# A change to a kernel

A Trainium2 kernel in raw Bass. Each change is traced through the code before it is run; then its result is given, and at the end why.

## The inputs

From the reference program:

~~~python
kernel_name = 'mk_macaron_d1_jaxref_r4_401141'
_drawn_inputs = setup_inputs
def setup_inputs(seed: int=0):
    np.random.seed(seed)
    _w = jnp.asarray
    def _L0_attn_setup():
        import jax, jax.numpy as jnp
        import numpy as np
        B, L, D, H = (2, 512, 256, 16)
        d = D // H
        key = jax.random.key(seed)
        ks = jax.random.split(key, 6)
        X = jax.random.normal(ks[0], (B, L, D), dtype=jnp.float32)
        scale = 0.02
        Wq = scale * jax.random.normal(ks[1], (D, D), dtype=jnp.float32)
        Wk = scale * jax.random.normal(ks[2], (D, D), dtype=jnp.float32)
        Wv = scale * jax.random.normal(ks[3], (D, D), dtype=jnp.float32)
        Wc = scale * jax.random.normal(ks[4], (D, D), dtype=jnp.float32)
        Ltri = scale * jax.random.normal(ks[5], (H, d, d), dtype=jnp.float32)
        return {'X': X, 'Wq': Wq, 'Wk': Wk, 'Wv': Wv, 'Wc': Wc, 'Ltri': Ltri}
    _L0_attn_in = _L0_attn_setup()
    def _L0_ffn_setup():
        import math
        import jax, jax.numpy as jnp
        import numpy as np
        TOP_K = 2
        CAP_FACTOR = 1.25
        CLAMP = 10000.0
        key = jax.random.key(seed)
        k1, k2, k3, k4, k5 = jax.random.split(key, 5)
        B, S, D, F, E = (4, 512, 256, 1024, 8)
        std = 0.02
        return {'x': jax.random.normal(k1, (B, S, D), dtype=jnp.float32), 'Wr': jax.random.normal(k2, (D, E), dtype=jnp.float32) * std, 'W1': jax.random.normal(k3, (E, D, F), dtype=jnp.float32) * std, 'W3': jax.random.normal(k4, (E, D, F), dtype=jnp.float32) * std, 'W2': jax.random.normal(k5, (E, F, D), dtype=jnp.float32) * std}
    _L0_ffn_in = _L0_ffn_setup()
    _d = {'L0_attn_X': _L0_attn_in['X'], 'L0_attn_Wq': _L0_attn_in['Wq'], 'L0_attn_Wk': _L0_attn_in['Wk'], 'L0_attn_Wv': _L0_attn_in['Wv'], 'L0_attn_Wc': _L0_attn_in['Wc'], 'L0_attn_Ltri': _L0_attn_in['Ltri'], 'L0_ffn_Wr': _L0_ffn_in['Wr'], 'L0_ffn_W1': _L0_ffn_in['W1'], 'L0_ffn_W3': _L0_ffn_in['W3'], 'L0_ffn_W2': _L0_ffn_in['W2']}
    _x0 = _d['L0_attn_X']
    _d['L0_attn_X'] = jax.random.normal(jax.random.fold_in(jax.random.key(seed), 1), (4, 2048, 256), dtype=_x0.dtype)
    del _x0
    return _d
def setup_inputs(seed=0):
    import zlib
    import numpy as np
    out = dict(_drawn_inputs(seed))
    spreads = {}
    factors = {'L0_attn_Wq': 3.036,
     'L0_attn_Wk': 2.973,
     'L0_attn_Wv': 3.026,
     'L0_attn_Wc': 2.998,
     'L0_attn_Ltri': 4.086,
     'L0_ffn_Wr': 12.063,
     'L0_ffn_W1': 3.937,
     'L0_ffn_W3': 3.898,
     'L0_ffn_W2': 3.884}
    for name, (base, spread) in spreads.items():
        noise = np.random.default_rng([zlib.crc32(name.encode()), seed]).standard_normal(out[name].shape)
        drawn = base * np.exp(spread * noise) if base else spread * noise
        out[name] = jnp.asarray(drawn.astype(out[name].dtype))
    for name, factor in factors.items():
        out[name] = (out[name] * factor).astype(out[name].dtype)
    return out
~~~

## The kernel

This version passes the check below. Parts that the changes do not touch are left out, as marked.

~~~python
from contextlib import ExitStack
import concourse.bass as bass
from concourse import mybir
F32 = mybir.dt.float32
F32R = mybir.dt.float32r
BF16 = mybir.dt.bfloat16
F16 = mybir.dt.float16
I32 = mybir.dt.int32
U32 = mybir.dt.uint32
ALU = mybir.AluOpType
ACT = mybir.ActivationFunctionType
AX_X = mybir.AxisListType.X
# ... lines 13 to 18 left out
F = 1024
KF = F // P
# ... lines 21 to 24 left out
BIG, SMALL = 4, 3
UPE = CAP // P
MIN_UNITS, GAP = 13, 15
MAX_BIG, MAX_SMALL, MAX_TILES = 3, 4, 6
RESULTS = {SMALL: (0, 2, 1), BIG: (0, 2, 3, 1)}
TAIL = 2 * BIG
SLOTS = E * CAP
WCOLS = KD * 2 * F + KF * D
W2AT = KD * 2 * F
PIECES = 12
PIECE = WCOLS // PIECES
QUAD = 4
# ... lines 37 to 48 left out
EPS = 1e-5
# ... lines 50 to 58 left out
MG = 8
NCH = T // P
CB = 2048 // P
MGS = NCH // MG
MQ = MG // QUAD
# ... lines 64 to 72 left out
def mm3(pe, out, a, b, first, last):
    pe.matmul(out, a[0], b[0], start=first, stop=False)
    pe.matmul(out, a[0], b[1], start=False, stop=False)
    return pe.matmul(out, a[1], b[0], start=False, stop=last)
# ... lines 77 to 85 left out
def inverse_root(dve, y, seed, v):
    dve.tensor_scalar(seed, v.bitcast(I32), 1, None, ALU.logical_shift_right)
    dve.drain()
    dve.tensor_scalar(y.bitcast(I32), seed, -1.0, RSQRT_SEED, ALU.mult, ALU.add)
    dve.drain()
    for _ in range(3):
        s = seed.bitcast(F32)
        dve.tensor_tensor(s, y, y, ALU.mult)
        dve.drain()
        dve.scalar_tensor_tensor(s, s, -0.5, v, ALU.mult, ALU.mult)
        dve.drain()
        dve.scalar_tensor_tensor(y, s, 1.5, y, ALU.add, ALU.mult)
        dve.drain()
class Norm:
    def __init__(self, m, name, n):
        self.n = n
        self.stats = m.sb(name + "_stats", [P, n, 6])
        self.mv = m.sb(name + "_mv", [P, n, 2])
        self.var = m.sb(name + "_var", [P, n])
        self.rstd = m.sb(name + "_rstd", [P, n])
        self.seed = m.sb(name + "_seed", [P, n], I32)
# ... lines 107 to 120 stand in the diff
                                 ALU.mult, ALU.mult).then_inc(done, 1)
class Router:
    def __init__(self, m, k, n, rank_bank, table_bank, rank_at=0):
        self.k, self.table_bank, self.rank_bank, self.RANK_AT = k, table_bank, rank_bank, rank_at
        self.ring = n // QUAD
        self.lg = m.sb("r_lg", [P, n, E])
        self.rest = m.sb("r_rest", [P, n, E])
        self.same = m.sb("r_same", [P, n, E])
        self.key = m.sb("r_key", [P, n, E])
        self.top = m.sb("r_top", [P, n, TOPK])
        self.left = m.sb("r_left", [P, n, TOPK])
# ... lines 132 to 174 left out
    def choose_made(self, dve, raw):
        n = raw.shape[1]
        dve.tensor_scalar(self.lg[:, 0:n], raw, -CLAMP, CLAMP, ALU.max, ALU.min)
        self.choose_top(dve, n)
    def choose_scaled(self, dve, raw, rstd):
        n = raw.shape[1]
        dve.tensor_tensor(self.lg[:, 0:n], raw, rstd.unsqueeze(2).broadcast_to([P, n, E]), ALU.mult)
# ... lines 182 to 200 left out
    def choose_top(self, dve, n):
        dve.drain()
        self.first_of(dve, self.lg[:, 0:n], 0)
        dve.scalar_tensor_tensor(self.rest[:, 0:n], self.oh[:, 0:n, 0, :], -TAKEN, self.lg[:, 0:n], ALU.mult, ALU.add)
        dve.drain()
        self.first_of(dve, self.rest[:, 0:n], 1)
        dve.tensor_tensor(self.chosen[:, 0:n], self.oh[:, 0:n, 0, :], self.oh[:, 0:n, 1, :],
                          ALU.add).then_inc(self.chosen_ready, 1)
    def weigh(self, act, g, n):
        act.wait_ge(self.diff_ready, g + 1)
        act.activation(self.exp[:, 0:n], self.diff[:, 0:n], ACT.Exp).then_inc(self.exp_ready, 1)
# ... lines 212 to 223 left out
    def place_first(self, dve, g, n):
        oh, ohpos = self.oh[:, 0:n], self.ohpos[:, 0:n]
        dve.wait_ge(self.rank_made, g + 1)
        dve.tensor_tensor(self.pos[:, 0:n], self.rank_out(n),
                          self.k.region[:].unsqueeze(1).broadcast_to([P, n, E]), ALU.add).then_inc(self.rank_read, 1)
        dve.tensor_reduce(self.more[:], self.chosen[:, 0:n].rearrange("p c e -> p e c"), AX_X, ALU.add)
        dve.drain()
        dve.tensor_tensor(self.seen[:], self.seen[:], self.more[:], ALU.add).then_inc(self.seen_ready, 1)
        dve.tensor_tensor(ohpos, oh, self.pos[:, 0:n].unsqueeze(2).broadcast_to([P, n, TOPK, E]), ALU.mult)
        dve.wait_ge(self.exp_ready, g + 1)
        dve.tensor_scalar(self.den[:, 0:n], self.exp[:, 0:n], 1.0, 1e-12, ALU.add, ALU.add)
        dve.drain()
        dve.tensor_reduce(self.slotf[:, 0:n], ohpos, AX_X, ALU.add)
        dve.reciprocal(self.prob[:, 0:n, 0], self.den[:, 0:n])
        dve.drain()
    def place_rest(self, dve, b, q, rows):
# ... lines 240 to 242 left out
        dve.scalar_tensor_tensor(self.rank[:, 0:n], self.left[:, 0:n], float(CAP), self.slotf[:, 0:n], ALU.mult, ALU.add)
# ... lines 244 to 252 left out
        dve.tensor_tensor(self.colf[b][:, 0:n], col, self.drop[:, 0:n], ALU.add).then_inc(self.placed, 1)
# ... lines 254 to 256 left out
        dve.tensor_tensor(rows, self.gates[:, 0:n, 0, :], self.gates[:, 0:n, 1, :], ALU.add).then_inc(self.gated, 1)
# ... lines 258 to 267 left out
    def pick_cols(self, dve, g, b, q, i):
        dve.wait_ge(self.placed, g + 1)
        wait(dve, self.tabled, q + 1 - self.ring)
        for c in range(QUAD):
            code = self.k.code[:, q * QUAD + c:q * QUAD + c + 1]
            for j in range(TOPK):
                ins = dve.tensor_scalar(self.picked_col[:, self.ring_at(q) + c, j, :], self.k.steps[:],
                                        self.colf[b][:, i * QUAD + c, j:j + 1], code, ALU.is_equal, ALU.mult)
        ins.then_inc(self.cols_ready, 1)
    def tabulate(self, pe, q, first, last):
# ... lines 278 to 282 left out
        for c in range(QUAD):
            for j in range(TOPK):
                ins = pe.matmul(self.table_bank[:, 0:SCOLS], self.picked_row[:, self.ring_at(q) + c, j, :],
                                self.picked_col[:, self.ring_at(q) + c, j, :],
                                start=(first and c == 0 and j == 0), stop=(last and c == QUAD - 1 and j == TOPK - 1))
        ins.then_inc(self.tabled, 1)
    def read_table(self, dve, marks, token):
# ... lines 290 to 296 left out
        dve.scalar_tensor_tensor(token[:, 0:SCOLS], self.codes[:], -float(CODE), self.unfilled[:], ALU.add,
                                 ALU.add).then_inc(self.slots_ready, 1)
# ... lines 299 to 302 left out
    def read_counts(self, dve):
        dve.wait_ge(self.count_made, 1)
        dve.tensor_scalar(self.lg[:, 0, :], self.rank_bank[:, self.RANK_AT:self.RANK_AT + E], float(CAP), float(P - 1),
                          ALU.min, ALU.add).then_inc(self.count_read, 1)
    def tiles(self, dve, table):
# ... lines 308 to 320 left out
        dve.tensor_tensor(units, units, odd, ALU.add)
        dve.drain()
        dve.tensor_scalar(oddi, units, 3.0, -2.0, ALU.mult, ALU.add)
# ... lines 324 to 328 left out
        dve.scalar_tensor_tensor(units, odd, -3.0, units, ALU.mult, ALU.add)
        dve.tensor_scalar(table.small[:], odd, 1.0, None, ALU.add)
        dve.drain()
        dve.tensor_scalar(units, units, -6.0, 0.25, ALU.add, ALU.mult)
        dve.drain()
        dve.tensor_copy(table.big[:], units)
        dve.scalar_tensor_tensor(count, odd, 2.0, units, ALU.add, ALU.add)
        dve.drain()
        dve.tensor_tensor_scan(scan, count, zero, 0.0, ALU.add, ALU.add)
# ... lines 338 to 340 left out
class Ahead:
    def __init__(self, m):
        self.xrow = m.sb("xrow", [P, BIG, DX])
        self.rows_loaded = [m.sem(f"rows_loaded{i}") for i in range(2)]
        self.x_first = [m.sem(f"x1_first{i}") for i in range(MG // 2)]
        self.x_loaded = [m.sem(f"x1_loaded{b}") for b in range(3)]
    def gather(self, pool, xn, token, phase):
        for sub in range(BIG):
            pool.indirect_dma_start(
                self.xrow[:, sub, :], None, xn, bass.IndirectOffsetOnAxis(ap=token[:, sub:sub + 1], axis=0),
                bounds_check=ROWS - 1, oob_is_err=True).then_inc(self.rows_loaded[phase], 16)
    def load_x1(self, sp, x1, x1_g):
        for i in range(MG // 2):
            sp.dma_start(x1[:, 0, 2 * i:2 * i + 2], x1_g[0][:, 2 * i:2 * i + 2]).then_inc(self.x_first[i], 16)
# ... lines 355 to 359 left out
class Setup:
# ... lines 361 to 422 left out
    def numbers(self, dve):
        k = self.k
        dve.wait_ge(self.masks0, 1)
        dve.tensor_scalar(k.experts_left[:], k.expert_i[:], -1.0, float(E), ALU.mult, ALU.add)
        dve.tensor_copy(k.region[:], k.region_i[:])
        dve.tensor_copy(k.steps[:], k.steps_i[:])
        dve.tensor_scalar(k.token[:], k.token[:], float(CODE), None, ALU.add)
        dve.tensor_scalar(k.spare_code[:], k.spare[:, 0:BIG], float(CODE), None, ALU.add)
# ... lines 431 to 492 left out
def load_expert(sp, w, e, raw, raw_loaded):
    w1, w3, w2 = w
    pick = (lambda t: t[e]) if isinstance(e, int) else (lambda t: t[bass.ds(e, 1)].rearrange("o a b -> (o a) b"))
    for q in range(PIECES):
        if q * PIECE < W2AT:
            kk, col = divmod(q * PIECE, 2 * F)
            src = pick(w1 if col < F else w3)[kk * P:(kk + 1) * P, col % F:col % F + PIECE]
            dst = piece(raw, q)
        else:
            row = (q * PIECE - W2AT) // D * P
            src = pick(w2)[row:row + PIECE // D * P, :].rearrange("(k p) d -> p k d", p=P)
            dst = piece(raw, q).rearrange("p (k d) -> p k d", d=D)
        sp.dma_start(dst, src).then_inc(raw_loaded[q], 16)
def wait_raw(eng, raw_loaded, n, q=None):
    if q is None:
        for q in range(PIECES):
            eng.wait_ge(raw_loaded[q], 16 * (n + 1))
    else:
        eng.wait_ge(raw_loaded[q], 16 * (n + 1))
def route_phase(nc, k, attention, x_in, xn_out, x1_out, out, slot_token, w, slot_a, raw, raw_loaded, ahead,
                tiles_out):
    with ExitStack() as ctx:
# ... lines 515 to 520 left out
        turn_banks = [m.ps(f"turn{i}") for i in range(2)]
# ... lines 522 to 536 left out
        w_low = m.sem("w_low")
# ... lines 538 to 541 left out
        x_g, x1_g, xn_g = (t[0:T, :].rearrange("(g c p) d -> g p c d", p=P, c=NB) for t in (x_in, x1_out, xn_out))
        def slot(b):
            return (b + 1) % RING
        def loads(b):
            return b // RING + (b % RING != 0)
        def chunks(g):
            return GROUPS[g][1] * NB
        def pair(g, p):
            return GROUPS[g][0] * NB // 2 + p
        def quad(g, i):
            return GROUPS[g][0] * NB // QUAD + i
        def quads(g):
# ... lines 554 to 560 stand in the diff
                    sp.dma_start(xin[:, slot(b)], x_g[b]).then_inc(x_loaded[slot(b)], 16)
                def next_load(b):
                    sp.wait_ge(xn_ready, NB // 2 * (b + 1))
                    load(b + RING)
                def store(b):
                    sp.dma_start(xn_g[b], xn[:, slot(b)]).then_inc(xn_stored[slot(b)], 16)
                for i in range(NB // 2):
                    sp.dma_start(xin[:, slot(0), 2 * i:2 * i + 2], x_g[0][:, 2 * i:2 * i + 2]).then_inc(x_first[i], 16)
                sp.wait_ge(wr_blank, 1)
                su.load_router(sp)
                load(1)
                load(2)
                su.load(sp)
                load(3)
                for g, (b, n) in enumerate(GROUPS):
                    for i in range(n):
                        if b + i + RING < BLOCKS:
                            next_load(b + i)
                    if g == 1:
                        load_expert(sp, w, 0, raw, raw_loaded)
# ... lines 581 to 588 stand in the diff
            def _(act):
                def norm_pair(g, p):
                    if p == 0:
                        act.wait_ge(n_ready, g + 1)
                    b = GROUPS[g][0] + 2 * p // NB
                    if 2 * p % NB == 0:
                        wait(act, xn_stored[slot(b)], 16 * (b // RING))
                    for c in (2 * p, 2 * p + 1):
                        ins = act.activation(at(xn, g, c)[:, 0:D], at(xin, g, c), ACT.Identity,
                                             scale=norm[g % 2].rstd[:, c:c + 1], bias=norm[g % 2].shift[:, c:c + 1])
                    ins.then_inc(xn_ready, 1)
                def keep_xnT(g, p):
# ... lines 601 to 616 left out
                def high_w(q):
                    wait_raw(act, raw_loaded, 0, q)
                    act.activation(piece(slot_a[:, 0], q), piece(raw, q), ACT.Copy).then_inc(w_high, 1)
# ... lines 620 to 636 left out
                for g in range(GR):
                    if g + 1 < GR:
                        front(g + 1, lambda: r.weigh(act, g, chunks(g)))
                    else:
                        r.weigh(act, g, chunks(g))
# ... lines 642 to 650 left out
            @block.vector
            def _(dve):
# ... lines 653 to 668 left out
                def low_w(q):
                    dve.wait_ge(w_high, q + 1)
                    dve.tensor_tensor(piece(slot_a[:, 1], q), piece(raw, q), piece(slot_a[:, 0], q).bitcast(F32),
                                      ALU.subtract).then_inc(w_low, 1)
# ... lines 673 to 684 left out
                for g in range(GR):
# ... lines 686 to 692 left out
                    for i in quads(g):
                        r.pick_cols(dve, g, g % 2, quad(g, i), i)
# ... lines 695 to 701 left out
                for q in range(LOW_BY_POOL, PIECES):
                    low_w(q)
                r.tiles(dve, tiles_out)
            @block.gpsimd
            def _(pool):
                su.make_masks(pool)
                pool.wait_ge(su.marks, 1)
                for g in range(GR - 1):
                    for i in quads(g):
                        r.pick_rows(pool, g, g % 2, quad(g, i), i)
                    if g >= 1:
                        for q in range(2 * g - 2, 2 * g):
                            pool.wait_ge(w_high, q + 1)
                            pool.tensor_tensor(piece(slot_a[:, 1], q), piece(raw, q), piece(slot_a[:, 0], q).bitcast(F32),
                                               ALU.subtract).then_inc(w_low, 1)
                pool.wait_ge(cleared, 16 * 3)
                for i in range(RING):
                    pool.wait_ge(xn_stored[i], 16 * (BLOCKS // RING))
                pool.wait_ge(r.slots_ready, 1)
                ahead.gather(pool, xn_out, slot_token, 0)
            @block.tensor
            def _(pe):
                def turn(g, p):
                    n = pair(g, p)
                    pe.wait_ge(xn_ready, n + 1)
                    wait(pe, xnT_ready, n - 1)
                    bank = turn_banks[n % 2]
                    for c in range(2):
                        for h in range(KD):
                            to = (h * 2 + c) * P
                            ins = pe.transpose(bank[:, to:to + P], at(xn, g, 2 * p + c)[:, h * P:(h + 1) * P], k.ident[:])
                    ins.then_inc(turned, 1)
                def logits(g, i):
                    q = quad(g, i)
# ... lines 736 to 752 left out
                def front(g):
                    pairs = chunks(g) // 2
                    for p in range(pairs):
                        turn(g, p)
# ... lines 757 to 793 left out
def expert_phase(nc, k, name, phase, xn, acc, slot_token, w, slot_a, raw, raw_loaded, ahead, table, loaded):
    with ExitStack() as ctx:
# ... lines 796 to 810 left out
        h = [m.sb("h_hi", [P, KF, WIDE], F32R), m.sb("h_lo", [P, KF, WIDE], F32R)]
# ... lines 812 to 828 left out
        y_made = m.sem("y_made")
# ... lines 830 to 834 left out
        w_low = m.sem("w_low")
        WORDS = 16 * BIG
        def counts(eng, e):
            return (eng.value_load(table.first[0:1, bass.ds(e, 1)], min_val=0, max_val=E * MAX_TILES),
                    eng.value_load(table.big[0:1, bass.ds(e, 1)], min_val=1, max_val=MAX_BIG),
                    eng.value_load(table.small[0:1, bass.ds(e, 1)], min_val=1, max_val=MAX_SMALL))
        def expert(eng, tile, e, s):
            f, big, small = counts(eng, e)
            tile(e, s, SMALL, True, e * UPE, f)
            with eng.Fori(0, big) as t:
                tile(e, s, BIG, False, e * UPE + SMALL + t * BIG, eng.snap(f + 1 + t))
            behind = eng.snap(f + 1 + big)
            at = eng.snap(e * UPE + SMALL + big * BIG)
            with eng.Fori(0, small) as t:
# ... lines 849 to 859 stand in the diff
                sp.wait_ge(w_low, PIECES * E)
                load_expert(sp, w, 0, raw, raw_loaded)
                wait_raw(sp, raw_loaded, loaded + E - 2)
                if phase == 0:
                    sp.wait_ge(w_low, PIECES * (E + 1))
                    sp.wait_ge(all_added, 1)
                    ahead.load_x1(sp, rows_of(raw), groups_of(acc))
            @block.gpsimd
            def _(pool):
                def gather(at, g):
                    wait_alone(pool, x_turned, KD * g + 2 * KD, k.passed)
# ... lines 871 to 874 left out
                def add(subs):
                    for sub in subs:
                        pool.indirect_dma_start(
                            acc, bass.IndirectOffsetOnAxis(ap=y_token[:, sub:sub + 1], axis=0),
                            yrow[:, sub, :], None, bounds_check=ROWS - 1, oob_is_err=True,
                            compute_op=ALU.add).then_inc(y_added, 16)
                def meta(g, adds):
                    if adds:
                        pool.wait_ge(y_added, WORDS * g - WORDS)
# ... lines 884 to 889 left out
                def hold(e, subs, at, g):
                    wait_alone(pool, held, g + 2, k.passed)
                    wait_alone(pool, x_loaded, WORDS * g + WORDS, k.passed)
# ... lines 893 to 896 left out
                def tile(e, subs, at, behind, g, adds=True):
                    hold(e, subs, at, g)
                    if adds:
                        wait_alone(pool, y_kept, BIG * g + BIG, k.passed)
                        add(range(BIG))
                    meta(g + 1, adds)
                    gather(behind, g)
                def expert(e, adds=True):
                    f, big, small = counts(pool, e)
                    at = e * UPE
                    tile(e, SMALL, at, at + SMALL if isinstance(e, int) else pool.snap(at + SMALL), f, adds)
                    with pool.Fori(0, big) as t:
                        own = pool.snap(at + SMALL + t * BIG)
                        tile(e, BIG, own, pool.snap(own + BIG), pool.snap(f + 1 + t))
                    number = pool.snap(f + 1 + big)
                    at_small = pool.snap(at + SMALL + big * BIG)
                    rest = pool.snap(at + UPE - at_small - small * SMALL)
                    with pool.Fori(0, small) as t:
                        own = pool.snap(at_small + t * SMALL)
                        last = pool.snap((t - small + MAX_SMALL + 1) // MAX_SMALL)
                        behind = nc.s_assert_within(
                            own + SMALL + last * rest, 0, SCOLS,
                            skip_runtime_bounds_check_because="counts are clamped: a column behind a tile, or the region's end")
                        tile(e, SMALL, own, pool.snap(behind), pool.snap(number + t))
# ... lines 921 to 933 left out
                add(range(BIG))
                pool.wait_ge(y_added, WORDS * n)
# ... lines 936 to 939 left out
                for sub, kept in zip(RESULTS[SMALL], (1, BIG - 1, BIG)):
                    wait_alone(pool, y_kept, BIG * n + BIG + kept, k.passed)
                    add((sub,))
                wait_alone(pool, y_added, WORDS * n + 16 * SMALL, k.passed)
                pool.nop().then_inc(all_added, 1)
                wait_alone(pool, x_loaded, WORDS * n + WORDS, k.passed)
            @block.tensor
            def _(pe):
                pe.nop().then_inc(x_turned, KD)
                pe.nop().then_inc(y_made, 1)
                def turn(n_loaded, subs=BIG):
                    pe.wait_ge(x_loaded, n_loaded)
                    for half in range(KD):
                        for sub in range(subs):
                            ins = pe.transpose(psx[:, half, sub * P:(sub + 1) * P],
                                               xrow[:, sub, half * P:(half + 1) * P], k.ident[:])
                        ins.then_inc(x_turned, 1)
                def tile(e, s, subs, first, at, g):
# ... lines 958 to 961 left out
                    def second(f, sub):
                        at = W2AT + f * D
                        own, bank = slice(sub * P, (sub + 1) * P), ybank[sub]
                        pe.matmul(bank[:].rearrange("p (u d) -> p u d", u=2), h[0][:, f, own],
                                  both[:, :, at:at + D], start=(f == 0), stop=False)
                        return pe.matmul(bank[:, D:2 * D], h[1][:, f, own], both[:, 0, at:at + D],
                                         start=False, stop=(f == KF - 1))
                    if first:
                        pe.wait_ge(w_low, PIECES * (e + 1))
                    pe.wait_ge(x_ready, g + 1)
                    for f in range(KF):
                        pe.wait_ge(hid_ready, KF * g + f + 1)
                        if f == 1:
                            pe.wait_ge(y_kept, BIG * g + 2 * BIG - 1)
                        for ps, base in ((ps1[f % 2], 0), (ps3[f % 2], F)):
                            for kk in range(KD):
                                ins = mm3(pe, ps[:, 0:n], wt(kk * 2 * F + base + f * P),
                                          (xT[0][:, kk, 0:n], xT[1][:, kk, 0:n]), kk == 0, kk == KD - 1)
                        ins.then_inc(h_made, 1)
                    turn(WORDS * g + 2 * WORDS)
                    pe.wait_ge(y_kept, BIG * g + 2 * BIG)
                    for f in range(KF - 1):
# ... lines 984 to 994 stand in the diff
                        ins.then_inc(y_made, 1)
# ... lines 996 to 1002 stand in the diff
            def _(act):
                def high_w(e, s, q):
                    wait_raw(act, raw_loaded, e + loaded - 1, q)
                    act.activation(piece(slots[1 - s][:, 0], q), piece(raw, q), ACT.Copy).then_inc(w_high, 1)
                def high_x(n, width=WIDE):
                    for half in range(KD):
                        act.wait_ge(x_turned, n + half)
                        act.activation(xT[0][:, half, 0:width], psx[:, half, 0:width], ACT.Copy).then_inc(x_high, 1)
                def tile(e, s, subs, first, at, g):
                    n = subs * P
                    if first:
                        act.wait_ge(y_made, BIG * g + 1)
                    for f in range(KF):
                        act.wait_ge(h_made, KF * g + f + 1)
                        act.wait_ge(hid_ready, KF * g + f + 1)
# ... lines 1018 to 1020 left out
                        act.wait_ge(hid_ready, KF * g + f + 3)
                        act.activation(h[0][:, f, 0:n], hid[:, f % 2, 0:n], ACT.Copy).then_inc(h_high, 1)
                    high_x(KD * g + 2 * KD + 1)
                    if first:
                        for q in range(KF, PIECES):
                            high_w(e, s, q)
                    act.wait_ge(y_meta, g + 3)
                    for i, sub in enumerate(RESULTS[subs]):
                        act.wait_ge(y_made, BIG * g + i + 2)
                        act.activation(yrow[:, sub, :], ybank[sub][:, 0:D], ACT.Copy,
                                       scale=y_weight[:, sub:sub + 1]).then_inc(y_scaled, 1 if sub != 1 else 1 + BIG - subs)
                high_x(KD + 1, SMALL * P)
                for e in range(E):
                    expert(act, tile, e, e % 2)
            @block.vector
            def _(dve):
                dve.nop().then_inc(hid_ready, 2)
                dve.nop().then_inc(w_low, PIECES)
                def low_w(e, s, q):
                    dve.wait_ge(w_high, PIECES * e + q + 1)
                    dve.tensor_tensor(piece(slots[1 - s][:, 1], q), piece(raw, q), piece(slots[1 - s][:, 0], q).bitcast(F32),
                                      ALU.subtract).then_inc(w_low, 1)
# ... lines 1043 to 1048 left out
                def tile(e, s, subs, first, at, g):
                    n = subs * P
                    for f in range(KF):
                        dve.wait_ge(gated, KF * g + f + 1)
                        dve.tensor_tensor(hid[:, f % 2, 0:n], ps3[f % 2][:, 0:n], gate[:, f % 2, 0:n],
                                          ALU.mult).then_inc(hid_ready, 1)
                        dve.wait_ge(h_high, KF * g + f + 1)
# ... lines 1056 to 1060 left out
                    if first:
                        for q in range(KF, PIECES):
                            low_w(e, s, q)
                    for i, sub in enumerate(RESULTS[subs]):
                        dve.wait_ge(y_scaled, BIG * g + i + 1)
                        ins = dve.scalar_tensor_tensor(yrow[:, sub, :], ybank[sub][:, D:2 * D], y_weight[:, sub:sub + 1],
                                                       yrow[:, sub, :], ALU.mult, ALU.add)
                        ins.then_inc(y_kept, 1 + BIG - subs if sub == subs - 1 else 1)
                low_x(1, SMALL * P)
                for e in range(E):
                    expert(dve, tile, e, e % 2)
def rows_of(raw):
    return raw[:].rearrange("p (b c d) -> p b c d", b=3, c=MG)
def groups_of(t):
    return t[0:T, :].rearrange("(g c p) d -> g p c d", p=P, c=MG)
def middle_phase(nc, k, x1_in, xn_out, x2_out, slot_token, raw, ahead, tiles_out):
    with ExitStack() as ctx:
        m = Memory(nc, ctx, "mi_")
        x1 = rows_of(raw)
        x2 = m.sb("x2", [P, 2, MG, D])
        xn2 = m.sb("xn2", [P, 2, MG, DX])
# ... lines 1082 to 1090 left out
        lgx = m.sb("lgx", [P, 2, MG, E])
        lgs = m.sb("lgs", [P, 2, MG, E])
        rsq = m.sb("rsq", [P, 2, MG])
        norm1 = [Norm(m, f"n1{b}", MG) for b in range(2)]
        norm2 = [Norm(m, f"n2{b}", MG) for b in range(2)]
        sc = m.ctx.enter_context(nc.psum_tensor("mi_sc", [P, 4, 512], F32))
        qk, xv, kv, yo = m.ps("qk"), m.ps("xv"), m.ps("kv"), m.ps("yo")
        r = Router(m, k, MG, xv, xv, rank_at=WV)
        tab = m.sb("tab", [P, SCOLS])
        x_first, x_loaded = ahead.x_first, ahead.x_loaded
        n1_ready = m.sem("n1_ready")
# ... lines 1102 to 1115 left out
        y_made = m.sem("y_made")
# ... lines 1117 to 1122 left out
        vzero = m.sem("vzero")
        tab_kept = m.sem("tab_kept")
        x1_g, x2_g, xn_g = (groups_of(t) for t in (x1_in, x2_out, xn_out))
        STEPS = range(-2, NCH + TAB + 1)
        def chunk(n):
            return 0 <= n < NCH
        def wait_x1(eng, g, c):
            if g == 0:
                if c % 2 == 0:
                    eng.wait_ge(x_first[c // 2], 16)
            elif c == 0:
# ... lines 1134 to 1140 stand in the diff
                    sp.dma_start(x1[:, g % 3], x1_g[g]).then_inc(x_loaded[g % 3], 16)
                load(1)
                load(2)
                for g in range(MGS):
                    sp.wait_ge(x2_ready, MG * (g + 1))
                    sp.dma_start(x2_g[g], x2[:, g % 2]).then_inc(x2_stored[g % 2], 16)
                    if g + 3 < MGS:
                        load(g + 3)
                    sp.wait_ge(xn2_made, MG * (g + 1))
                    sp.wait_ge(r.gated, g + 1)
                    sp.dma_start(xn_g[g], xn2[:, g % 2]).then_inc(xn2_stored[g % 2], 16)
                for b in range(2):
                    sp.wait_ge(x2_stored[b], 16 * (MGS // 2))
                    sp.wait_ge(xn2_stored[b], 16 * (MGS // 2))
            @block.gpsimd
            def _(pool):
                for b in range(3):
                    pool.memset(vpad[b][:], 0.0).then_inc(vzero, 1)
                for g in range(MGS - 1):
                    for i in range(MQ):
                        r.pick_rows(pool, g, g % 2, MQ * g + i, i)
                for b in range(2):
                    pool.wait_ge(xn2_stored[b], 16 * (MGS // 2))
                pool.wait_ge(r.slots_ready, 1)
                ahead.gather(pool, xn_out, slot_token, 1)
            @block.tensor
            def _(pe):
                def turn_x(n):
                    wait_x1(pe, *divmod(n, MG))
                    wait(pe, v_kept, n)
                    for half in range(KD):
                        ins = pe.transpose(xv[:, half * P:(half + 1) * P],
                                           x1[:, n // MG % 3, n % MG, half * P:(half + 1) * P], k.ident[:])
# ... lines 1174 to 1202 left out
                def attend(n):
# ... lines 1204 to 1216 left out
                    ins.then_inc(y_made, 1)
# ... lines 1218 to 1239 left out
                for n in STEPS:
                    g, c = divmod(n, MG)
                    if chunk(n + 2):
                        project_qk(n + 2)
                    if c == 3 and g >= 1:
                        r.ranks(pe, g - 1, MG)
                    if chunk(n + 2):
                        project_v(n + 2)
                    if chunk(n + 1):
                        scores(n + 1)
                    if c == TAB and g >= 1:
                        wait(pe, v_kept, min(n + 3, NCH))
                        if g == MGS:
                            pe.wait_ge(r.count_read, 1)
                        for i in range(MQ):
                            r.tabulate(pe, MQ * (g - 1) + i, i == 0, i == MQ - 1)
                    if chunk(n):
                        attend(n)
                        update(n)
                    if chunk(n + 2):
                        turn_k(n + 2)
                    if chunk(n + 3):
# ... lines 1262 to 1266 left out
                    if chunk(n):
                        project_out(n)
                    if n == NCH + COUNT:
                        r.count(pe, MGS)
            @block.scalar
            def _(act):
                def keep_x(n):
                    act.wait_ge(xt_made, n + 1)
                    act.activation(xT[n % 2][:], xv[:, 0:D].rearrange("p (a t) -> p a t", a=KD),
                                   ACT.Copy).then_inc(xT_ready, 1)
                def keep_k(n):
                    act.wait_ge(qk_made, n + 1)
                    act.activation(kT[n % 2][:], qk[:, D:2 * D].rearrange("p (a t) -> p a t", a=KD),
                                   ACT.Copy).then_inc(k_kept, 1)
                def keep_q(n):
                    q = qk[:, 0:D].rearrange("p (a t) -> p a t", a=KD)
                    act.activation(qeo[n % 2][:, :, 0, :], q, ACT.Copy, scale=k.even[:])
                    act.activation(qeo[n % 2][:, :, 1, :], q, ACT.Copy, scale=k.odd[:])
                    act.activation(qT[n % 3][:], q, ACT.Copy).then_inc(q_kept, 1)
# ... lines 1286 to 1293 stand in the diff
                    act.activation(lgx[:, g % 2, c, :], xv[:, D:WV], ACT.Copy).then_inc(v_kept, 1)
                def keep_y(n):
                    act.wait_ge(y_made, n + 1)
                    act.activation(yT[n % 2][:], yo[:, 0:D].rearrange("p (a t) -> p a t", a=KD),
                                   ACT.Copy).then_inc(yT_ready, 1)
                def keep_krow(n):
                    act.wait_ge(kr_made, n + 1)
                    act.activation(krow[n % 2][:], qk[:, 0:D], ACT.Copy).then_inc(kr_kept, 1)
                def norm_x2(g, c):
                    if c == 0:
                        act.wait_ge(n2_ready, g + 1)
                        wait(act, xn2_stored[g % 2], 16 * (g // 2))
                    act.activation(xn2[:, g % 2, c, 0:D], x2[:, g % 2, c, :], ACT.Identity,
                                   scale=norm2[g % 2].rstd[:, c:c + 1],
                                   bias=norm2[g % 2].shift[:, c:c + 1]).then_inc(xn2_made, 1)
                act.wait_ge(vzero, 3)
# ... lines 1310 to 1321 stand in the diff
                        keep_krow(n + 2)
                    if chunk(n + 3):
                        keep_x(n + 3)
# ... lines 1325 to 1330 stand in the diff
                    dve.wait_ge(sc_made, n + 1)
                    wait(dve, y_made, n - 1)
                    for i in range(4):
                        dve.tensor_tensor(prob[n % 2][:, i], sc[:, i, :].rearrange("p (h t) -> p h t", h=4),
                                          k.causal[:].unsqueeze(1).broadcast_to([P, 4, P]),
                                          ALU.mult).then_inc(prob_ready, 1)
                def keep_state(n):
                    if n % CB == CB - 1:
                        return
                    dve.wait_ge(kv_made, states(n) + 1)
                    wait(dve, y_made, n)
                    dve.tensor_tensor(state[(n + 1) % 2][:], kv[:, 0:D].rearrange("p (a t) -> p a t", a=KD),
                                      k.same_head[:].unsqueeze(1).broadcast_to([P, KD, P]),
                                      ALU.mult).then_inc(state_ready, 1)
                def add_out(n):
                    g, c = divmod(n, MG)
                    rstd = norm1[g % 2].rstd[:, c:c + 1]
                    dve.wait_ge(o_made, n + 1)
                    if c == 0:
                        wait(dve, x2_stored[g % 2], 16 * (g // 2))
                        wait(dve, xn2_made, MG * (g - 1))
                    dve.scalar_tensor_tensor(lgs[:, g % 2, c, :], yo[:, D:WV], rstd, lgx[:, g % 2, c, :],
                                             ALU.mult, ALU.add)
                    dve.scalar_tensor_tensor(x2[:, g % 2, c, :], yo[:, 0:D], rstd, x1[:, g % 3, c, :],
                                             ALU.mult, ALU.add).then_inc(x2_ready, 1)
# ... lines 1356 to 1364 stand in the diff
                    dve.wait_ge(x2_ready, n + 1)
                    norm2[g % 2].statistics(dve, x2[:, g % 2, c, :], c)
                def keep_table(g):
                    dve.wait_ge(r.tabled, MQ * (g + 1))
# ... lines 1369 to 1377 stand in the diff
                        wait(dve, v_kept, min(n + 3, NCH))
                        r.place_first(dve, g - 1, MG)
                    if chunk(n + 1):
                        mask(n + 1)
                    if n == NCH + COUNT:
                        r.read_counts(dve)
                    if c == TAB and g >= 1:
# ... lines 1385 to 1390 stand in the diff
                        r.choose_scaled(dve, lgs[:, (g - 1) % 2], norm2[(g - 1) % 2].rstd[:])
# ... lines 1392 to 1404 stand in the diff
                    if c == 4 and 0 <= g < MGS - 1:
                        moments_x1(g + 1)
                dve.drain()
                r.read_table(dve, tab[:], slot_token)
                r.tiles(dve, tiles_out)
class Constants:
    def __init__(self, m):
        self.ident = m.sb("ident", [P, P])
        self.before = m.sb("before", [P, P], BF16)
        self.ones = m.sb("ones", [P, P], BF16)
        self.causal = m.sb("causal", [P, P])
# ... lines 1416 to 1435 left out
def macaron(nc, x, wqT, wkT, wvT, wcT, wc, ltriT, wr, w1, w3, w2, out):
# ... lines 1437 to 1439 left out
    with ExitStack() as ctx:
# ... lines 1441 to 1443 left out
        raw_loaded = [m.sem(f"raw_loaded{q}") for q in range(PIECES)]
# ... lines 1445 to 1447 left out
        raw = m.sb("raw", [P, WCOLS])
        ahead = Ahead(m)
        route_phase(nc, k, attention, x, xn, x1, out, slot_token, weights, slot_a, raw, raw_loaded, ahead, tiles[0])
        expert_phase(nc, k, "e1_", 0, xn, x1, slot_token, weights, slot_a, raw, raw_loaded, ahead, tiles[0], 2)
        middle_phase(nc, k, x1, xn, out, slot_token, raw, ahead, tiles[1])
        expert_phase(nc, k, "e2_", 1, xn, out, slot_token, weights, slot_a, raw, raw_loaded, ahead, tiles[1], 2 + E)
# ... lines 1454 to 1475 left out
~~~

## The check

Each version is built for the chip and then run in the instruction-level simulator with its race detector on. The run must end, and the outputs must be finite and agree with the reference within bounds. A version can fail by a data race, a semaphore race, a deadlock, NaN or inf, wrong values, a read of memory that it has not written, or a refusal by the build. The simulator fills memory that was never written with NaN and refuses most reads of bytes that still belong to an earlier tile. The race detector takes semaphore waits and drains, with what follows from them, as order. Queue order serves between TensorE's matmuls and transposes, except in the row-tile case below; on another engine it does not order a compute instruction's write after an earlier compute instruction's read, whatever the distance. It also counts as data races, when nothing orders them, two engines on one PSUM bank and 32-partition quadrant, reads included; two matmuls from different row tiles of one tiling mode into one bank and quadrant; and two Pool instructions in which different Q7 cores both read or both write the same 16 partitions, the cores being counted from each operand's start partition. A wait on an engine's compute instruction covers its earlier compute instructions. Most reads of SBUF or PSUM bytes last written under another tensor's name are refused, padding included.

## Change 1, to the kernel above

~~~diff
--- before.py
+++ after.py
@@ -107,14 +107,14 @@
         self.shift = m.sb(name + "_shift", [P, n])
     def statistics(self, dve, src, c):
         dve.bn_stats(self.stats[:, c, :], src)
-    def deviation(self, dve, n):
-        dve.drain()
-        for c in range(n):
+    def deviation(self, dve, n, lo=0):
+        dve.drain()
+        for c in range(lo, n):
             dve.bn_aggr(self.mv[:, c, :], self.stats[:, c, :])
         dve.drain()
-        dve.tensor_scalar(self.var[:, 0:n], self.mv[:, 0:n, 1], EPS, None, ALU.add)
-        dve.drain()
-        inverse_root(dve, self.rstd[:, 0:n], self.seed[:, 0:n], self.var[:, 0:n])
+        dve.tensor_scalar(self.var[:, lo:n], self.mv[:, lo:n, 1], EPS, None, ALU.add)
+        dve.drain()
+        inverse_root(dve, self.rstd[:, lo:n], self.seed[:, lo:n], self.var[:, lo:n])
     def moments(self, dve, done, n):
         self.deviation(dve, n)
         dve.scalar_tensor_tensor(self.shift[:, 0:n], self.mv[:, 0:n, 0], -1.0, self.rstd[:, 0:n],
@@ -554,7 +554,7 @@
             return range(chunks(g) // QUAD)
         def at(t, g, c):
             return t[:, slot(GROUPS[g][0] + c // NB), c % NB]
-        with nc.Block() as block:
+        with nc.Block(no_gpsimd_drain=True) as block:
             @block.sync
             def _(sp):
                 def load(b):
@@ -581,8 +581,6 @@
                     sp.wait_ge(r.gated, g + 1)
                     for i in range(n):
                         store(b + i)
-                sp.wait_ge(w_low, PIECES)
-                load_expert(sp, w, 1, raw, raw_loaded)
                 for s in range(RING):
                     sp.wait_ge(xn_stored[s], 16 * (BLOCKS // RING))
             @block.scalar
@@ -849,11 +847,10 @@
                 tile(e, s, SMALL, False, at + t * SMALL, eng.snap(behind + t))
         def total(eng):
             return eng.value_load(table.first[0:1, E:E + 1], min_val=3 * E, max_val=E * MAX_TILES)
-        with nc.Block() as block:
+        with nc.Block(no_gpsimd_drain=True) as block:
             @block.sync
             def _(sp):
-                if loaded > 2:
-                    load_expert(sp, w, 1, raw, raw_loaded)
+                load_expert(sp, w, 1, raw, raw_loaded)
                 with sp.Fori(0, E - 2) as e:
                     sp.wait_ge(w_low, PIECES * (e + 2))
                     load_expert(sp, w, e + 2, raw, raw_loaded)
@@ -984,11 +981,13 @@
                         pe.wait_ge(h_ready, KF * g + f + 1)
                         second(f, 0)
                     pe.wait_ge(hid_ready, KF * g + KF + 2)
-                    for f in range(KF - 1):
+                    for f in range(2):
                         second(f, 2)
                     pe.wait_ge(h_ready, KF * g + KF)
-                    for sub in (0, 2):
-                        second(KF - 1, sub).then_inc(y_made, 1)
+                    second(KF - 1, 0).then_inc(y_made, 1)
+                    for f in range(2, KF):
+                        ins = second(f, 2)
+                    ins.then_inc(y_made, 1)
                     if subs == BIG:
                         for f in range(KF):
                             ins = second(f, 3)
@@ -996,7 +995,7 @@
                     for f in range(KF):
                         ins = second(f, 1)
                     ins.then_inc(y_made, 1 + BIG - subs)
-                turn(16 * SMALL, SMALL)
+                turn(WORDS, SMALL)
                 for e in range(E):
                     expert(pe, tile, e, e % 2)
             @block.scalar
@@ -1134,7 +1133,7 @@
                 eng.wait_ge(x_loaded[g % 3], 16 * (g // 3 + (g % 3 != 0)))
         def states(n):
             return (CB - 1) * (n // CB) + n % CB
-        with nc.Block() as block:
+        with nc.Block(no_gpsimd_drain=True) as block:
             @block.sync
             def _(sp):
                 def load(g):
@@ -1286,8 +1285,10 @@
                 def keep_v(n):
                     g, c = divmod(n, MG)
                     act.wait_ge(v_made, n + 1)
-                    if c == 0:
-                        act.wait_ge(n1_ready, g + 1)
+                    if n == 0:
+                        act.wait_ge(n1_ready, 1)
+                    if n == 2 or c == 0 and g >= 1:
+                        act.wait_ge(n1_ready, g + 2)
                     v = vpad[n % 3][:].rearrange("p i (u e) -> p i u e", e=HD)[:, :, 0:4:3, :]
                     act.activation(v, xv[:, 0:D].rearrange("p (i u e) -> p i u e", u=2, e=HD), ACT.Copy,
                                    scale=rsq[:, g % 2, c:c + 1])
@@ -1310,12 +1311,14 @@
                 keep_x(0)
                 for n in STEPS:
                     g, c = divmod(n, MG)
-                    if c == 2 and g >= 1:
-                        r.weigh(act, g - 1, MG)
                     if chunk(n + 2):
                         keep_k(n + 2)
-                        keep_v(n + 2)
-                        keep_q(n + 2)
+                        if n + 2 == 0:
+                            keep_q(n + 2)
+                            keep_v(n + 2)
+                        else:
+                            keep_v(n + 2)
+                            keep_q(n + 2)
                     if chunk(n):
                         keep_y(n)
                     if chunk(n + 2):
@@ -1325,6 +1328,8 @@
                     if 1 <= c <= 4 and g >= 1:
                         norm_x2(g - 1, 2 * c - 2)
                         norm_x2(g - 1, 2 * c - 1)
+                    if c == 2 and g >= 1:
+                        r.weigh(act, g - 1, MG)
             @block.vector
             def _(dve):
                 def mask(n):
@@ -1356,9 +1361,9 @@
                 def stats_x1(g, c):
                     wait_x1(dve, g, c)
                     norm1[g % 2].statistics(dve, x1[:, g % 3, c, :], c)
-                def moments_x1(g):
-                    norm1[g % 2].deviation(dve, MG)
-                    dve.tensor_tensor(rsq[:, g % 2, :], norm1[g % 2].rstd[:], norm1[g % 2].rstd[:],
+                def moments_x1(g, lo=0, hi=MG):
+                    norm1[g % 2].deviation(dve, hi, lo)
+                    dve.tensor_tensor(rsq[:, g % 2, lo:hi], norm1[g % 2].rstd[:, lo:hi], norm1[g % 2].rstd[:, lo:hi],
                                       ALU.mult).then_inc(n1_ready, 1)
                 def stats_x2(n):
                     g, c = divmod(n, MG)
@@ -1369,9 +1374,12 @@
                     dve.tensor_tensor(tab[:], tab[:], xv[:, 0:SCOLS], ALU.add).then_inc(tab_kept, 1)
                 r.start(dve)
                 dve.memset(tab[:], 0.0)
-                for c in range(MG):
+                for c in range(2):
                     stats_x1(0, c)
-                moments_x1(0)
+                moments_x1(0, 0, 2)
+                for c in range(2, MG):
+                    stats_x1(0, c)
+                moments_x1(0, 2, MG)
                 for n in STEPS:
                     g, c = divmod(n, MG)
                     if c == 3 and g >= 1:
@@ -1385,6 +1393,12 @@
                         keep_table(g - 1)
                     if chunk(n):
                         keep_state(n)
+                    last = g == MGS - 1
+                    if c in (5, 6) and last:
+                        r.pick_cols(dve, g - 1, (g - 1) % 2, MQ * (g - 1) + c - 5, c - 5)
+                    if chunk(n):
+                        add_out(n)
+                        stats_x2(n)
                     if c == 0 and g >= 1:
                         norm2[(g - 1) % 2].moments(dve, n2_ready, MG)
                     if c == 1 and g >= 1:
@@ -1392,13 +1406,10 @@
                     if c == 3 and g >= 1:
                         wait(dve, xn2_stored[(g - 1) % 2], 16 * ((g - 1) // 2))
                         r.place_rest(dve, (g - 1) % 2, MQ * (g - 1), xn2[:, (g - 1) % 2, :, D:DX])
-                    if c in (5, 6) and g >= 1:
+                    if c in (5, 6) and g >= 1 and not last:
                         r.pick_cols(dve, g - 1, (g - 1) % 2, MQ * (g - 1) + c - 5, c - 5)
                         if g == MGS:
                             r.pick_rows(dve, g - 1, (g - 1) % 2, MQ * (g - 1) + c - 5, c - 5)
-                    if chunk(n):
-                        add_out(n)
-                        stats_x2(n)
                     if c < 4 and 0 <= g < MGS - 1:
                         stats_x1(g + 1, 2 * c)
                         stats_x1(g + 1, 2 * c + 1)
~~~

### Trace

1. Hunks in order.
 - `Norm.deviation` gains `lo`; its slices of stats, mv, var, rstd and seed become `lo:n`.
 - Three blocks become `nc.Block(no_gpsimd_drain=True)`.
 - Route SP loses `sp.wait_ge(w_low, PIECES)` and `load_expert(sp, w, 1, ...)`; expert SP now always loads expert 1 first.
 - Expert PE: most of sub 2's `second` calls move after sub 0's last. The first `turn` waits for `WORDS` instead of `16 * SMALL`.
 - Middle ACT: `keep_v` waits on `n1_ready` differently; `keep_q`/`keep_v` swap for chunk 0; `r.weigh` goes to the end of the step.
 - Middle DVE: `moments_x1(0)` is split into columns 0:2 and 2:8. `add_out`/`stats_x2` move ahead of moments, choose, place_rest and pick_cols, except that pick_cols stays ahead when `g == MGS - 1`.

2. `deviation`. With `lo=0` it is the old code, so `moments` is unchanged. With (0,2) and then (2,8) the column ranges are disjoint. Each call opens with a drain, and `inverse_root` ends with one before `rsq` reads rstd. The `bn_stats` for columns 0 and 1 wait on `x_first[0]` through `wait_x1`; columns 2 to 7 wait on the next three.

3. `n1_ready`. Group 0 now increments twice and every later group once, so group g is complete at g+2. `keep_v(0)` waits for 1 and reads `rsq[:, 0, 0]`; chunk 1 reads column 1, covered by the same wait. `keep_v(2)` waits for 2. For g=1, c=0 the wait is 3, met by the increment of `moments_x1(1)`; for g=7 it is 9, and the total is 2+7=9. The second half writes `rsq` columns 2:8 while ACT may read 0 or 1: different bytes. Counts agree.

4. `keep_q(0)` before `keep_v(0)`. Both follow `keep_k(0)`, whose `act.wait_ge(qk_made, 1)` covers the qk reads. `qeo[0]` and `qT[0]` have no earlier readers at chunk 0. PE can run `project_v(0)` into xv while ACT reads qk; these are separate `m.ps` tensors. Nothing printed makes `v_made` 1 depend on `v_kept` 1, although the body of `project_v` is left out.

5. `r.weigh` at the end of step c=2. It waits for `diff_ready`, which comes from the choose work that DVE does at c=1. DVE needs `exp_ready` in `place_first` at c=3. Between the old and new places ACT runs `keep_y`, `keep_krow`, `keep_x` and `norm_x2`. Could one of them need DVE's step 3? `norm_x2` needs `n2_ready` (DVE c=0) and `xn2_stored` of two groups before; the others need PE step 2 or the start of PE step 3's predecessors. DVE's `wait(dve, v_kept, min(n + 3, NCH))` at step 3 needs `keep_v` of ACT step 3, which follows weigh and needs only PE's `project_v`. No cycle shows.

6. `add_out` ahead of the router work: can it deadlock? At c=0 it waits for `xn2_made` MG*(g-1), that is groups 0..g-2. ACT finishes group g-2 at c=4 of group g-1, using moments from c=0 there. `x2_stored` for group g-2 follows SP's iteration g-3, whose `r.gated` came at c=3 of group g-2. All are earlier steps. For g=1 both targets are 0.

7. PE side of the same move. `add_out(n)` waits for `o_made`, from the end of PE step n. PE step c=3 runs `r.ranks(g - 1)`, which needs choose from DVE c=1: an earlier step. PE at c=TAB tabulates before `project_out(n)` and needs `cols_ready` from pick_cols at c=5 and 6. If TAB were 6, `add_out` would block pick_cols and close a loop. TAB's value is left out. However, DVE runs `keep_table`, which waits for `r.tabled`, ahead of pick_cols in the same step, and did so in the passing version too. TAB=5 or 6 would already have stopped there; a TAB below 5 would be worse. So TAB is 7 and the picks are a step earlier.

8. pick_cols order for the last group. At g=7, c=5 and 6 it runs once, ahead of `add_out`; for g=1..6 and g=8 it runs in the later branch. No group is picked twice or missed: g=8 is not `last`, and `pick_rows` on DVE stays at `g == MGS`. Its ring wait at q=12 needs `tabled` 11, given by group 5's table at c=7 of g=6. It also waits for `placed`, which orders colf.

9. DVE hazards after the move. `add_out(n)` writes `lgs[:, g % 2]` and `x2[:, g % 2]`; choose and moments use parity (g-1)%2. The choose read of that lgs parity two groups back is followed by many drains. `norm2[g % 2]` statistics and `norm2[(g-1) % 2].moments` are separate objects, and `deviation` opens with a drain. ACT's read of `norm2[(g-1) % 2]` for group g-3 is covered by the `xn2_made` wait now ahead of moments, or for g=8 by that of g=7 (groups 0..5). `stats_x2` still has `dve.wait_ge(x2_ready, n + 1)` in front.

10. Expert PE. After the f loop, `h_ready` covers f up to 6. `second(0, 2)` and `second(1, 2)` run, then the wait for KF*g+KF, then `second(7, 0)` with `y_made`, then f=2..7 of sub 2 with `y_made`. Sub 2 opens at f=0 and stops at 7. Sub 0's last matmul interleaves in `ybank[0]`, while ACT's later read of `ybank[0]` overlaps PE only in `ybank[2]`. Both are indexed by sub, each with 512 fp32 columns, the size of a bank in the Trainium skill's PSUM page. Increments per tile remain 4 in order 0, 2, (3), 1, matching `RESULTS`.

11. `turn(WORDS, SMALL)` waits for 64. Can 64 be reached before any tile? `ahead.gather` issues BIG=4 DMAs of 16, and pool's `hold` for g=0 already waits for WORDS before the gather behind it. Reached; the stricter wait also needs all gathers.

12. The removed `w_low` wait. It ordered three things: low-half reads of raw before expert 1's load, the writes of `slot_a[:, 1]` before PE in the next phase, and the end of SP's work. DVE's pieces finish ahead of `r.tiles` and DVE's end of block. Pool's pieces are the question: its last pair follows its last `pick_rows`, so no printed semaphore wait covers it. Expert SP then overwrites raw, and PE's first `w_low` is met by DVE's nop of PIECES. Only the block's end remains, now without the Pool drain. An all-engine barrier still joins the blocks if the builder keeps one, and a wait on Pool's barrier instruction covers earlier Pool instructions under the check's rule. Whether the flag weakens that barrier is not printed.

13. DMAs across the blocks. `raw_loaded` counts stay: ACT for e=0 waits n=1, 32, given by the moved load. Gathers in flight at a block's end write `xrow`, owned by the outer `Ahead`, and signal its own `rows_loaded`. Expert pool ends with explicit waits on `y_added` and `x_loaded`; route and middle SP wait for their stores.

14. Weighing. No counted semaphore or slice comes out wrong, and no cycle was found. The riskiest new access is expert 1's DMA into raw after Pool's last low-half reads; what closes it is the block's closing barrier under the rule that a wait covers an engine's earlier instructions. Should that not hold, a data race on raw or `slot_a` would come first. The forecast is a pass.

Verdict before the run: it passes the check (chance of passing: 74 in 100).

### Result

The version failed with a data race.

~~~text
RaceCondition: Single-core race (core 0)
WRITE(c_raw) without proper synchronization with prior op READ(c_raw) which is Pool instruction #140, but this WRITE is only synchronized with Pool instructions through #139. The current op is SDMA packets on HWDGE queue of SP (qSPDynamicHW) engines 0,1,2,3,4,5,6,7,8,9,10,11,12,13,14,15 (#43 on engine 0).
Prior Instruction I-1332 :  PL TensorTensor wait:S[r1_w_high]>=5 out=[dt.float32r@c_wa_set+8192:[[12288, 128], [1, 512]]] in=[dt.float32@c_raw_set+2048:[[6144, 128], [1, 512]], dt.float32@c_wa_set+2048:[[12288, 128], [1, 512]]] op=AluOpType.subtract  update:S[r1_w_low]++1
Current Instruction I-2031 :  SP DMACopy out=[dt.float32@c_raw_set+2048:[[6144, 128], [1, 512]]] in=[dt.float32@w1_set+393216:[[1024, 128], [1, 512]]] queue=qSPDynamicHW mode=Copy oob_is_err=True cce_op=AluOpType.bypass single_packet=False ant_dge_precooked=True  update:S[c_raw_loaded4]+=16
~~~

## Trying a fix

Step 12 found this fault. Pool #140 (I-1332, waiting for `r1_w_high` 5) is piece 4's low-half subtraction; I-2031 is the moved load of expert 1, writing the same 512 columns at `raw`+2048. Without the Pool drain, the barrier covers Pool only through #139.

~~~diff
--- before.py
+++ after.py
@@ -582,4 +582,5 @@
                     for i in range(n):
                         store(b + i)
+                sp.wait_ge(w_low, PIECES)
                 for s in range(RING):
                     sp.wait_ge(xn_stored[s], 16 * (BLOCKS // RING))
~~~

The route phase makes 12 low pieces, each adding one to `w_low`, so SP's wait for `PIECES` covers Pool's and DVE's subtractions. SP's own wait orders the expert 1 load behind them, and the closing barrier passes that order to PE's reads of `slot_a`. The same wait stood there before the change, so a deadlock is unlikely. The load stays moved and the drains stay off. The main risk is a second fault in the middle phase that the early stop hid. Chance of passing: 82 in 100.

The patched version passed the check.

The run confirms that `w_low` at `PIECES` closes the reported race, and that no second fault stood behind it in this check; the patched version was not run on a chip. It cures the fault: SP cannot reach the block's end before all twelve subtractions have signalled. That Pool and DVE together make exactly twelve rests on `GR` and `LOW_BY_POOL`, whose values are left out. It takes back one of the two removed route lines; the moved load and the dropped drains stay. "The barrier covers Pool only through #139" reads too much into the message, which does not say what orders #139.

## Why change 1 failed

The rule is the check's: a write needs an order after the earlier read, by a wait or a drain. The passing kernel had it from the `w_low` wait directly before the load. The Trainium skill's GPSIMD page says completion gates only what waits on the instruction's semaphore, so a chip lacks this order too. Pool's later waits may make a collision rare; no chip run shows it (not run).

The trace in hindsight. Step 12 found the right place and then closed it wrongly. It noted that no printed semaphore wait covers Pool's last pair, then relied on "a wait on Pool's barrier instruction covers earlier Pool instructions". That assumed a barrier arrival which completes behind Pool's compute, while `no_gpsimd_drain=True` in the same change removes the drain that would provide it.

The Trainium skill's PSUM page warns that an increment on a sequencer-only instruction can fire while earlier engine work is in flight, and asks for a drain or an increment on the producer. The producer's increment is the route block's `w_low`, whose wait was deleted; the expert block's `w_low` is a new semaphore primed by `dve.nop().then_inc(w_low, PIECES)`. Those lines sufficed before the run. Step 14 repeated the assumption as the closing line. Step 5's list of what ACT runs between the old and new places of `r.weigh` omits `keep_k`, `keep_v` and `keep_q`; the patched version keeps that order and passed. Step 10's "overlaps PE only in `ybank[2]`" is too narrow: no printed wait stops PE from going on to `ybank[3]` and `ybank[1]` while ACT still reads `ybank[0]`. Those are other banks too, so it does no harm.

Step 12 also listed the low-half writes to `slot_a[:, 1]` before PE's reads. They were likely unordered for Pool's last pieces in the same way (not run), and SP's wait followed by the closing barrier orders them as well.

To carry over. When a change drops Pool's drain at a block's end and also deletes a semaphore wait on Pool's compute, find, for each last Pool compute instruction, a remaining order ahead of the next conflicting access to its bytes: a wait on its own increment or on that of a later Pool compute instruction, or a drain. Do not count a block boundary without that drain as completion.
